# Expert loop of the GNN and mixture-of-experts kernel: the residual add and output hand-off of each block move into the next block's steps, and the token prefetch moves into the last step

A Trainium2 kernel in raw Bass, reviewed for correctness before it was run.

## The reference

~~~python
import numpy as np
import jax
import jax.numpy as jnp
def _softmax(x, axis=-1):
    return jax.nn.softmax(x, axis=axis)
def _gelu(x):
    return jax.nn.gelu(x, approximate=True)
def _silu(x):
    return jax.nn.silu(x)
def _sigmoid(x):
    return jax.nn.sigmoid(x)
def _layernorm(x, axis=-1, eps=1e-05):
    m = jnp.mean(x, axis=axis, keepdims=True)
    v = jnp.var(x, axis=axis, keepdims=True)
    return (x - m) / jnp.sqrt(v + eps)
def _scatter_add(tgt, idx, src, axis=0):
    return tgt.at[idx].add(src)
def _segment_sum(src, seg, n):
    return jax.ops.segment_sum(src, seg, n)
kernel_name = 'mk_gnn_ffn_d1_gnn_r16_0338d9'
def setup_inputs(seed: int=0):
    np.random.seed(seed)
    _w = jnp.asarray
    def _rec_inputs():
        import jax
        import jax.numpy as jnp
        _gk = jax.random.key(seed)
        x = -0.000364 + 1 * jax.random.normal(jax.random.fold_in(_gk, 1), (625, 768), jnp.float32)
        src = jax.random.randint(jax.random.fold_in(_gk, 2), (20000,), 0, 625, jnp.int32)
        dst = jax.random.randint(jax.random.fold_in(_gk, 3), (20000,), 0, 625, jnp.int32)
        _o = jnp.argsort(dst, stable=True)
        src = src[_o]
        dst = dst[_o]
        return (x, src, dst)
    x, src, dst = _rec_inputs()
    def _L0_gnn_setup():
        import jax, jax.numpy as jnp
        import numpy as np
        N_NODES = 1250
        N_EDGES = 10000
        IN_DIM = 768
        HID = 256
        HEADS = 4
        OUT_DIM = 768
        LN_EPS = 1e-05
        def _add_self_loops(edge_index, n):
            loop = jnp.arange(n, dtype=edge_index.dtype)
            return jnp.concatenate([edge_index, jnp.stack([loop, loop])], axis=1)
        def gat_conv(x, edge_index, W, a_src, a_dst, bias, heads, out_ch, concat):
            n = x.shape[0]
            ei = _add_self_loops(edge_index, n)
            src, dst = (ei[0], ei[1])
            xl = (x @ W).reshape(n, heads, out_ch)
            alpha_src = jnp.einsum('nhc,hc->nh', xl, a_src)
            alpha_dst = jnp.einsum('nhc,hc->nh', xl, a_dst)
            e = jax.nn.leaky_relu(alpha_src[src] + alpha_dst[dst], 0.2)
            m = jax.ops.segment_max(e, dst, num_segments=n)
            e = jnp.exp(e - m[dst])
            s = jax.ops.segment_sum(e, dst, num_segments=n)
            alpha = e / (s[dst] + 1e-16)
            msg = xl[src] * alpha[:, :, None]
            out = jax.ops.segment_sum(msg, dst, num_segments=n)
            out = out.reshape(n, heads * out_ch) if concat else out.mean(axis=1)
            return out + bias
        def layer_norm(x, g, b):
            mu = jnp.mean(x, axis=-1, keepdims=True)
            var = jnp.var(x, axis=-1, keepdims=True)
            return (x - mu) * jax.lax.rsqrt(var + LN_EPS) * g + b
        key = jax.random.key(seed)
        ks = jax.random.split(key, 16)
        s = 0.02
        HC = HID * HEADS
        return {'x': jax.random.normal(ks[0], (N_NODES, IN_DIM), jnp.float32), 'edge_index': jax.random.randint(ks[1], (2, N_EDGES), 0, N_NODES, jnp.int64 if jax.config.jax_enable_x64 else jnp.int32), 'W1': jax.random.normal(ks[2], (IN_DIM, HC), jnp.float32) * s, 'a_src1': jax.random.normal(ks[3], (HEADS, HID), jnp.float32) * s, 'a_dst1': jax.random.normal(ks[4], (HEADS, HID), jnp.float32) * s, 'b1': jnp.zeros((HC,), jnp.float32), 'g1': jnp.ones((HC,), jnp.float32), 'be1': jnp.zeros((HC,), jnp.float32), 'Wr1': jax.random.normal(ks[5], (IN_DIM, HC), jnp.float32) * s, 'br1': jnp.zeros((HC,), jnp.float32), 'W2': jax.random.normal(ks[6], (HC, OUT_DIM), jnp.float32) * s, 'a_src2': jax.random.normal(ks[7], (1, OUT_DIM), jnp.float32) * s, 'a_dst2': jax.random.normal(ks[8], (1, OUT_DIM), jnp.float32) * s, 'b2': jnp.zeros((OUT_DIM,), jnp.float32), 'g2': jnp.ones((OUT_DIM,), jnp.float32), 'be2': jnp.zeros((OUT_DIM,), jnp.float32), 'Wr2': jax.random.normal(ks[9], (HC, OUT_DIM), jnp.float32) * s, 'br2': jnp.zeros((OUT_DIM,), jnp.float32)}
    _L0_gnn_all = _L0_gnn_setup()
    _L0_gnn_in = {k: v for k, v in _L0_gnn_all.items() if k in ('W1', 'a_src1', 'a_dst1', 'b1', 'g1', 'be1', 'Wr1', 'br1', 'W2', 'a_src2', 'a_dst2', 'b2', 'g2', 'be2', 'Wr2', 'br2')}
    del _L0_gnn_all
    def _L0_ffn_setup():
        import jax, jax.numpy as jnp
        import numpy as np
        B, T, D = (2, 1024, 768)
        H, HS = (12, 64)
        E, K = (8, 1)
        DF = 4 * D
        EPS = 1e-05
        def _ln(x, g, b):
            mu = jnp.mean(x, axis=-1, keepdims=True)
            var = jnp.mean(jnp.square(x - mu), axis=-1, keepdims=True)
            return (x - mu) * jax.lax.rsqrt(var + EPS) * g + b
        key = jax.random.key(seed)
        ks = jax.random.split(key, 12)
        s = 0.02
        return {'x': jax.random.normal(ks[0], (B, T, D), dtype=jnp.float32), 'ln1_g': jnp.ones((D,), jnp.float32), 'ln1_b': jnp.zeros((D,), jnp.float32), 'ln2_g': jnp.ones((D,), jnp.float32), 'ln2_b': jnp.zeros((D,), jnp.float32), 'Wq': jax.random.normal(ks[1], (H, D, HS), jnp.float32) * s, 'Wk': jax.random.normal(ks[2], (H, D, HS), jnp.float32) * s, 'Wv': jax.random.normal(ks[3], (H, D, HS), jnp.float32) * s, 'Wp': jax.random.normal(ks[4], (D, D), jnp.float32) * s, 'bp': jnp.zeros((D,), jnp.float32), 'Wg': jax.random.normal(ks[5], (D, E), jnp.float32) * s, 'W1': jax.random.normal(ks[6], (E, D, DF), jnp.float32) * s, 'b1': jnp.zeros((E, DF), jnp.float32), 'W2': jax.random.normal(ks[7], (E, DF, D), jnp.float32) * s, 'b2': jnp.zeros((E, D), jnp.float32)}
    _L0_ffn_all = _L0_ffn_setup()
    _L0_ffn_in = {k: v for k, v in _L0_ffn_all.items() if k in ('ln1_g', 'ln1_b', 'ln2_g', 'ln2_b', 'Wq', 'Wk', 'Wv', 'Wp', 'bp', 'Wg', 'W1', 'b1', 'W2', 'b2')}
    del _L0_ffn_all
    return {'x': x, 'src': src, 'dst': dst, 'L0_gnn_W1': _L0_gnn_in['W1'], 'L0_gnn_a_src1': _L0_gnn_in['a_src1'], 'L0_gnn_a_dst1': _L0_gnn_in['a_dst1'], 'L0_gnn_b1': _L0_gnn_in['b1'], 'L0_gnn_g1': _L0_gnn_in['g1'], 'L0_gnn_be1': _L0_gnn_in['be1'], 'L0_gnn_Wr1': _L0_gnn_in['Wr1'], 'L0_gnn_br1': _L0_gnn_in['br1'], 'L0_gnn_W2': _L0_gnn_in['W2'], 'L0_gnn_a_src2': _L0_gnn_in['a_src2'], 'L0_gnn_a_dst2': _L0_gnn_in['a_dst2'], 'L0_gnn_b2': _L0_gnn_in['b2'], 'L0_gnn_g2': _L0_gnn_in['g2'], 'L0_gnn_be2': _L0_gnn_in['be2'], 'L0_gnn_Wr2': _L0_gnn_in['Wr2'], 'L0_gnn_br2': _L0_gnn_in['br2'], 'L0_ffn_ln1_g': _L0_ffn_in['ln1_g'], 'L0_ffn_ln1_b': _L0_ffn_in['ln1_b'], 'L0_ffn_ln2_g': _L0_ffn_in['ln2_g'], 'L0_ffn_ln2_b': _L0_ffn_in['ln2_b'], 'L0_ffn_Wq': _L0_ffn_in['Wq'], 'L0_ffn_Wk': _L0_ffn_in['Wk'], 'L0_ffn_Wv': _L0_ffn_in['Wv'], 'L0_ffn_Wp': _L0_ffn_in['Wp'], 'L0_ffn_bp': _L0_ffn_in['bp'], 'L0_ffn_Wg': _L0_ffn_in['Wg'], 'L0_ffn_W1': _L0_ffn_in['W1'], 'L0_ffn_b1': _L0_ffn_in['b1'], 'L0_ffn_W2': _L0_ffn_in['W2'], 'L0_ffn_b2': _L0_ffn_in['b2']}
def reference(x, src, dst, L0_gnn_W1, L0_gnn_a_src1, L0_gnn_a_dst1, L0_gnn_b1, L0_gnn_g1, L0_gnn_be1, L0_gnn_Wr1, L0_gnn_br1, L0_gnn_W2, L0_gnn_a_src2, L0_gnn_a_dst2, L0_gnn_b2, L0_gnn_g2, L0_gnn_be2, L0_gnn_Wr2, L0_gnn_br2, L0_ffn_ln1_g, L0_ffn_ln1_b, L0_ffn_ln2_g, L0_ffn_ln2_b, L0_ffn_Wq, L0_ffn_Wk, L0_ffn_Wv, L0_ffn_Wp, L0_ffn_bp, L0_ffn_Wg, L0_ffn_W1, L0_ffn_b1, L0_ffn_W2, L0_ffn_b2):
    import jax
    import jax.numpy as jnp
    def _L0_gnn_ref(x, edge_index, W1, a_src1, a_dst1, b1, g1, be1, Wr1, br1, W2, a_src2, a_dst2, b2, g2, be2, Wr2, br2):
        import jax, jax.numpy as jnp
        import numpy as np
        N_NODES = 1250
        N_EDGES = 10000
        IN_DIM = 768
        HID = 256
        HEADS = 4
        OUT_DIM = 768
        LN_EPS = 1e-05
        def _add_self_loops(edge_index, n):
            loop = jnp.arange(n, dtype=edge_index.dtype)
            return jnp.concatenate([edge_index, jnp.stack([loop, loop])], axis=1)
        def gat_conv(x, edge_index, W, a_src, a_dst, bias, heads, out_ch, concat):
            n = x.shape[0]
            ei = _add_self_loops(edge_index, n)
            src, dst = (ei[0], ei[1])
            xl = (x @ W).reshape(n, heads, out_ch)
            alpha_src = jnp.einsum('nhc,hc->nh', xl, a_src)
            alpha_dst = jnp.einsum('nhc,hc->nh', xl, a_dst)
            e = jax.nn.leaky_relu(alpha_src[src] + alpha_dst[dst], 0.2)
            m = jax.ops.segment_max(e, dst, num_segments=n)
            e = jnp.exp(e - m[dst])
            s = jax.ops.segment_sum(e, dst, num_segments=n)
            alpha = e / (s[dst] + 1e-16)
            msg = xl[src] * alpha[:, :, None]
            out = jax.ops.segment_sum(msg, dst, num_segments=n)
            out = out.reshape(n, heads * out_ch) if concat else out.mean(axis=1)
            return out + bias
        def layer_norm(x, g, b):
            mu = jnp.mean(x, axis=-1, keepdims=True)
            var = jnp.var(x, axis=-1, keepdims=True)
            return (x - mu) * jax.lax.rsqrt(var + LN_EPS) * g + b
        h0 = x
        h = gat_conv(x, edge_index, W1, a_src1, a_dst1, b1, HEADS, HID, True)
        h = layer_norm(h, g1, be1)
        h = jax.nn.relu(h)
        h = h + (h0 @ Wr1 + br1)
        h1 = h
        h = gat_conv(h, edge_index, W2, a_src2, a_dst2, b2, 1, OUT_DIM, False)
        h = layer_norm(h, g2, be2)
        h = h + (h1 @ Wr2 + br2)
        return h
    def _L0_ffn_ref(x, ln1_g, ln1_b, ln2_g, ln2_b, Wq, Wk, Wv, Wp, bp, Wg, W1, b1, W2, b2):
        import jax, jax.numpy as jnp
        import numpy as np
        B, T, D = (2, 1024, 768)
        H, HS = (12, 64)
        E, K = (8, 1)
        DF = 4 * D
        EPS = 1e-05
        def _ln(x, g, b):
            mu = jnp.mean(x, axis=-1, keepdims=True)
            var = jnp.mean(jnp.square(x - mu), axis=-1, keepdims=True)
            return (x - mu) * jax.lax.rsqrt(var + EPS) * g + b
        b, t, d = x.shape
        h = _ln(x, ln1_g, ln1_b)
        q = jnp.einsum('btd,hds->bhts', h, Wq)
        k = jnp.einsum('btd,hds->bhts', h, Wk)
        v = jnp.einsum('btd,hds->bhts', h, Wv)
        scores = jnp.einsum('bhts,bhus->bhtu', q, k) * d ** (-0.5)
        causal = jnp.tril(jnp.ones((t, t), dtype=bool))
        scores = jnp.where(causal, scores, -jnp.inf)
        att = jax.nn.softmax(scores, axis=-1)
        out = jnp.einsum('bhtu,bhus->bhts', att, v)
        out = out.transpose(0, 2, 1, 3).reshape(b, t, d)
        x = x + out @ Wp + bp
        h2 = _ln(x, ln2_g, ln2_b).reshape(-1, d)
        gate_logits = h2 @ Wg
        w, sel = jax.lax.top_k(gate_logits, K)
        w = jax.nn.softmax(w.astype(jnp.float32), axis=-1).astype(x.dtype)
        n = h2.shape[0]
        combine = jnp.zeros((n, Wg.shape[1]), x.dtype).at[jnp.arange(n)[:, None], sel].add(w)
        hid = jax.nn.relu(jnp.einsum('nd,edf->enf', h2, W1) + b1[:, None, :])
        y = jnp.einsum('enf,efd->end', hid, W2) + b2[:, None, :]
        moe = jnp.einsum('ne,end->nd', combine, y)
        return x + moe.reshape(b, t, d)
    edge_index = jnp.stack([src, dst])
    x = x + _L0_gnn_ref(_layernorm(x, axis=-1), edge_index, L0_gnn_W1, L0_gnn_a_src1, L0_gnn_a_dst1, L0_gnn_b1, L0_gnn_g1, L0_gnn_be1, L0_gnn_Wr1, L0_gnn_br1, L0_gnn_W2, L0_gnn_a_src2, L0_gnn_a_dst2, L0_gnn_b2, L0_gnn_g2, L0_gnn_be2, L0_gnn_Wr2, L0_gnn_br2)
    x = x + _L0_ffn_ref(_layernorm(x, axis=-1)[None], L0_ffn_ln1_g, L0_ffn_ln1_b, L0_ffn_ln2_g, L0_ffn_ln2_b, L0_ffn_Wq, L0_ffn_Wk, L0_ffn_Wv, L0_ffn_Wp, L0_ffn_bp, L0_ffn_Wg, L0_ffn_W1, L0_ffn_b1, L0_ffn_W2, L0_ffn_b2)[0]
    return x
_drawn_inputs = setup_inputs
def setup_inputs(seed=0):
    import zlib
    import numpy as np
    out = dict(_drawn_inputs(seed))
    spreads = {'L0_gnn_b1': (0.0, 0.1),
     'L0_gnn_g1': (1.0, 0.2),
     'L0_gnn_be1': (0.0, 0.1),
     'L0_gnn_br1': (0.0, 0.1),
     'L0_gnn_b2': (0.0, 0.1),
     'L0_gnn_g2': (1.0, 0.2),
     'L0_gnn_be2': (0.0, 0.1),
     'L0_gnn_br2': (0.0, 0.1),
     'L0_ffn_ln1_g': (1.0, 0.2),
     'L0_ffn_ln1_b': (0.0, 0.1),
     'L0_ffn_ln2_g': (1.0, 0.2),
     'L0_ffn_ln2_b': (0.0, 0.1),
     'L0_ffn_bp': (0.0, 0.1),
     'L0_ffn_b1': (0.0, 0.269),
     'L0_ffn_b2': (0.0, 0.1)}
    factors = {'L0_ffn_Wq': 8.0, 'L0_ffn_Wk': 8.0, 'L0_gnn_a_dst2': 3.244}
    for name, (base, spread) in spreads.items():
        noise = np.random.default_rng([zlib.crc32(name.encode()), seed]).standard_normal(out[name].shape)
        drawn = base * np.exp(spread * noise) if base else spread * noise
        out[name] = jnp.asarray(drawn.astype(out[name].dtype))
    for name, factor in factors.items():
        out[name] = (out[name] * factor).astype(out[name].dtype)
    return out
~~~

## The kernel before

This version passed the check below.

Parts that the change does not touch are left out, as marked.

~~~python
from contextlib import ExitStack
import concourse.bass as bass
from concourse import mybir
F32, F16, I32, U32 = mybir.dt.float32, mybir.dt.float16, mybir.dt.int32, mybir.dt.uint32
ACT = mybir.ActivationFunctionType
ALU = mybir.AluOpType
AX_X = mybir.AxisListType.X
BIG = 1e30
BANK = 512
SLOT = 2 * BANK
SLOTS = 4
def item_plan(T, HEADS, FH, FC):
    plan = [(("edges",), "D"), (("bounds",), "D")]
    plan += [(("x0T", t), "AD"[t % 2]) for t in range(T)]
    for t in range(T):
        plan += [(("xl1", t), "A"), (("count", t), "D")]
    for layer, heads in ((1, HEADS), (2, 1)):
        if layer == 2:
            for t in range(T + 1):
                if t < T:
                    plan.append((("h1T", t), "D"))
                if t >= 1:
# ... lines 23 to 60 left out
def gnn_moe_kernel(nc, x, src, dst, g_W1, g_as1, g_ad1, g_b1, g_g1, g_be1, g_Wr1, g_br1, g_W2, g_as2, g_ad2,
                   g_b2, g_g2, g_be2, g_Wr2, g_br2, ln1_g, ln1_b, ln2_g, ln2_b, Wq, Wk, Wv, Wp, bp, Wg,
                   W1, b1, W2, b2, out):
    N, D = x.shape
    NE = src.shape[0]
    P = 125
    T = N // P
    HEADS, HID = g_as1.shape
    HC = HEADS * HID
    FH, _, HS = Wq.shape
    E, _, DF = W1.shape
    KD, KH = D // 128, HC // 128
    FC = FH * HS // 128
    G, J = 40, NE // (40 * P)
    assert T * P == N and G * J * P == NE and FC * 128 == FH * HS and HS == 64
    SCALE = float(D) ** -0.5
    EPS = 1e-5
    PP, NP = P + 1, N + 1
    C, CW = 6, DF // 6
    CK = CW // 128
    assert CW == BANK and C % 2 == 0
    BR = 128
    NB = T + E - 1
    assert BR * T >= N
    plan = item_plan(T, HEADS, FH, FC)
    item = {name: n for n, (name, _) in enumerate(plan)}
# ... lines 87 to 89 left out
    hs_dram = nc.dram_tensor("sorted_tokens", [(NB + 2) * BR, D], F32, kind="Internal").ap()
    ts_dram = nc.dram_tensor("sorted_totals", [(NB + 2) * BR, D], F32, kind="Internal").ap()
    is_dram = nc.dram_tensor("sorted_ids", [(NB + 2) * BR, 1], I32, kind="Internal").ap()
    NOWHERE = 1 << 20
    with ExitStack() as ctx:
        def sem(name):
            return ctx.enter_context(nc.semaphore(name))
        SW = 6144
        area = ctx.enter_context(nc.sbuf_tensor("area", [128, 6 * SW], F32))
        TW, XW, CWD = KH * (N + 1), T * D, T * N
        low = ctx.enter_context(nc.sbuf_tensor("low", [128, TW + 2 * XW + CWD], F32))
        psum = ctx.enter_context(nc.psum_tensor("psum", [128, SLOTS * SLOT], F32))
# ... lines 102 to 105 left out
        T_ = low[:, 0:TW]
        X_ = low[0:P, TW:TW + XW]
        S_ = low[0:P, TW + XW:TW + 2 * XW]
        C_ = low[0:P, TW + 2 * XW:TW + 2 * XW + CWD]
# ... lines 110 to 119 left out
        SCALE_UP = 64.0
# ... lines 121 to 123 left out
        AHEAD_G = 4
# ... lines 125 to 146 left out
        QW, KW = T * PP // 2, FC * NP // 2
# ... lines 148 to 150 left out
        QT = [[v3(q_places[2 * h + part].bitcast(F16), T) for part in range(2)] for h in range(FH)]
        KT = [v3(A(3, part * KW, KW).bitcast(F16), FC) for part in range(2)]
        Vt = [v3(A(2, part * T * D // 2, T * D // 2, P).bitcast(F16), T) for part in range(2)]
        O = v3(A(0, 0, T * D, P), T)
# ... lines 155 to 158 left out
        ROWS = 5
# ... lines 160 to 169 left out
        RING = 6
        raw = [low[:, at + q * W1W:at + (q + 1) * W1W] for at in (TW, TW + 2 * XW, TW + XW) for q in range(2)]
        assert W1W == W2W and 2 * W1W + D <= XW and 2 * W1W <= CWD
        y_o = low[:, TW + 2 * W1W:TW + 2 * W1W + D]
        xt = T_[:, 0:D]
        turned = v3(xt, KD)
        at_t = [D]
        def carve(n):
# ... lines 178 to 184 left out
        UNITS = [(w, c, q) for s in range(1, C + 2) for w, c in ((1, s - 1), (2, s - 2)) if 0 <= c < C
                 for q in range(2)]
        U = len(UNITS)
# ... lines 188 to 195 left out
        smalls = ctx.enter_context(nc.sbuf_tensor("smalls", [128, 528], F32))
# ... lines 197 to 217 left out
        ids = small(128, 1, dt=U32)
        tab = small(1, 4, NB, dt=I32)
        nblocks = small(1, 1, dt=I32)
        at3 = 4096 + 2 * N + 4 * J * G
        g_i, mm_s, v_b = A(3, at3, 2, G), A(3, at3 + 2, 2, G), A(3, at3 + 4, 2 * T, G)
        first_node, touches = A(3, at3 + 14, T, G), A(3, at3 + 19, T, G)
        vm, rr, ri = A(3, at3 + 24, 1, 2 * T), A(3, at3 + 25, 2 * T, 1), A(3, at3 + 35, 2 * T, 1).bitcast(I32)
        nowhere = A(3, at3 + 45, NB + 2).bitcast(I32)
        assert at3 + 45 + NB + 2 <= SW
        at2 = [5120]
        def scratch(parts, *shape):
# ... lines 229 to 236 left out
        nblk, nblk_sum, start, active, active_sum, order, base8, junk8 = (scratch(P, E) for _ in range(8))
        block_no, match, prod, tab_f = scratch(1, NB), scratch(1, NB, E), scratch(1, NB, E), scratch(1, 4, NB)
        before = A(3, 2 * KW + N + D, PP // 2, P).bitcast(F16)[:, 0:P]
        ones16 = scratch(P, PP // 2).bitcast(F16)[:, 0:P]
# ... lines 241 to 277 left out
        turned_ok = sem("turned_ok")
        xt_in, xt_used, xtT, ht_ok = sem("xt_in"), sem("xt_used"), sem("xtT"), sem("ht_ok")
        hid_mm, hid_cp, hid_tr, hid_relu, hid_used = (sem(n) for n in ("hid_mm", "hid_cp", "hid_tr", "hid_relu", "hid_used"))
        hidhi_ok = sem("hidhi_ok")
        y_cp, y_out, rest_in = sem("y_cp"), sem("y_out"), sem("rest_in")
        tokens_drained, go = sem("tokens_drained"), sem("go")
        ids_scattered, totals_scattered = sem("ids_scattered"), sem("totals_scattered")
# ... lines 285 to 288 left out
        def free(pe, name):
            if item[name] >= SLOTS:
                who, n = emptied[item[name] - SLOTS]
                pe.wait_ge(act_emptied if who == "A" else dve_emptied, n)
        def done(eng, name):
            eng.wait_ge(made, item[name] + 1)
        def was_emptied(eng, name):
            who, n = emptied[item[name]]
            eng.wait_ge(act_emptied if who == "A" else dve_emptied, n)
        def tview(name, k, n, parts=128):
            return v3(place(name, k * 128, parts), k)[:, :, 0:n]
        def bcast(row, parts):
            return bass.AP(tensor=row.tensor, offset=row.offset, ap=[[0, parts], [1, row.shape[0]]])
        def spread(ap, shape, keep):
            steps = [[0, shape[1]], [0, shape[2]]]
            steps[keep - 1] = [1, shape[keep]]
            return bass.AP(tensor=ap.tensor, offset=ap.offset, ap=[[ap.ap[0][0], shape[0]], *steps])
        PARTS = ((0, 0), (0, 1), (1, 0))
        POOL_UNITS = [u for u in range(U) if u % 3 == 2]
        def wait_split(eng, a, u, back_=0):
            mine = POOL_UNITS if u in POOL_UNITS else [k for k in range(U) if k not in POOL_UNITS]
            eng.wait_ge(pool_low_ok if u in POOL_UNITS else dve_low_ok,
                        a * len(mine) + (1 + back_) * len(mine) + mine.index(u) + 1)
        def wait_chunk(eng, a, w, c):
            wait_split(eng, a, unit_of[w, c, 1])
            if (unit_of[w, c, 1] in POOL_UNITS) != (unit_of[w, c, 0] in POOL_UNITS):
                wait_split(eng, a, unit_of[w, c, 0])
        HALVES = (slice(0, 64), slice(64, 128))
        AHEAD, PER_STEP = 3, U // (C + 2)
        assert U % (C + 2) == 0
        def slice_(convert, a, b, k):
            for u in range(k * PER_STEP, (k + 1) * PER_STEP):
                convert(a, b, u)
        def expert_blocks(eng, convert, first_tokens, block_steps, block_end):
            blocks = eng.value_load(nblocks[0:1, 0:1], min_val=1, max_val=NB)
            first_tokens(0)
            for k in range(AHEAD):
                slice_(convert, 0, 0, k)
            with eng.Fori(0, blocks) as b:
                e = eng.value_load(tab[0:1, 0, bass.ds(b, 1)], min_val=0, max_val=E - 1)
                a = eng.value_load(tab[0:1, 1, bass.ds(b, 1)], min_val=0, max_val=E - 1)
                is_first = eng.value_load(tab[0:1, 2, bass.ds(b, 1)], min_val=0, max_val=1)
                new_next = eng.value_load(tab[0:1, 3, bass.ds(b, 1)], min_val=0, max_val=1)
                SPLIT = C + 2 - AHEAD
                with eng.If(is_first > 0):
                    for s_ in range(SPLIT):
                        block_steps(b, e, s_)
                        slice_(convert, a, b, s_ + AHEAD)
                with eng.Else():
                    for s_ in range(SPLIT):
                        block_steps(b, e, s_)
                with eng.If(new_next > 0):
                    for s_ in range(SPLIT, C + 2):
                        block_steps(b, e, s_)
                        slice_(convert, a + 1, b + 1, s_ - SPLIT)
                with eng.Else():
                    for s_ in range(SPLIT, C + 2):
                        block_steps(b, e, s_)
                block_end(b)
        block = ctx.enter_context(nc.Block())
        @block.sync
        def _(sp):
            sp.dma_start(edge_i[:, 0, :], src.rearrange("(g n) -> g n", g=G)).then_inc(edges_in, 16)
            sp.dma_start(edge_i[:, 1, :], dst.rearrange("(g n) -> g n", g=G)).then_inc(edges_in, 16)
            for t in range(T):
                sp.dma_start(tok[:, t, :], x[t * P:(t + 1) * P, :]).then_inc(x_in, 16)
            sp.dma_start(w1_g, g_W1.rearrange("(k p) n -> p k n", p=128)).then_inc(w1g_in, 16)
            sp.dma_start(wr1_g, g_Wr1.rearrange("(k p) n -> p k n", p=128)).then_inc(wr1g_in, 16)
            for r, a in zip(row_a, (g_as1, g_ad1)):
                sp.dma_start(r, bcast(a.rearrange("h c -> (h c)"), P)).then_inc(arows1_in, 16)
            for n, a in (("br1", g_br1), ("b1", g_b1), ("g1", g_g1), ("be1", g_be1)):
                sp.dma_start(row1[n], bcast(a, P)).then_inc(rows1_in, 16)
            for i, a in enumerate((ln1_g, ln1_b, ln2_g, ln2_b)):
                sp.dma_start(cols[:, i, :], a.rearrange("(k p) -> p k", p=128),
                             allow_slow_non_contiguous=True).then_inc(small_in, 16)
            sp.dma_start(wg_s[:, :, :], Wg.rearrange("(k p) e -> p k e", p=128)).then_inc(small_in, 16)
            done(sp, ("count", T - 1))
            sp.dma_start(v3(staged, KH), g_W2.rearrange("(k p) n -> p k n", p=128)).then_inc(w2g_in, 16)
            sp.wait_ge(g_low, 1)
            sp.dma_start(v3(staged, KH), g_Wr2.rearrange("(k p) n -> p k n", p=128)).then_inc(wr2g_in, 16)
            sp.wait_ge(epi_c, T)
            for n, a in (("br2", g_br2), ("b2", g_b2), ("g2", g_g2), ("be2", g_be2)):
                sp.dma_start(row2[n], bcast(a, P)).then_inc(rows2_in, 16)
            for r, a in zip(row_a2, (g_as2, g_ad2)):
                sp.dma_start(r, bcast(a.rearrange("h c -> (h c)"), P)).then_inc(arows2_in, 16)
            def load_heads(whole, W, signal):
                for k in range(KD):
                    sp.dma_start(v3(whole, KD)[:, k, :].rearrange("p (h s) -> p h s", h=FH),
# ... lines 377 to 393 left out
            sp.wait_ge(routed, 1)
            blocks = sp.value_load(nblocks[0:1, 0:1], min_val=1, max_val=NB)
            sp.wait_ge(summed, T)
            with sp.Fori(0, blocks) as b:
                e = sp.value_load(tab[0:1, 0, bass.ds(b, 1)], min_val=0, max_val=E - 1)
                a = sp.value_load(tab[0:1, 1, bass.ds(b, 1)], min_val=0, max_val=E - 1)
                is_first = sp.value_load(tab[0:1, 2, bass.ds(b, 1)], min_val=0, max_val=1)
                with sp.If(is_first > 0):
                    for u, (w, c, q) in enumerate(UNITS):
# ... lines 403 to 408 left out
                        if w == 1:
                            half_chunk = W1[bass.ds(e, 1), q * D // 2:(q + 1) * D // 2, c * CW:(c + 1) * CW]
                        else:
                            half_chunk = W2[bass.ds(e, 1), c * CW + q * CW // 2:c * CW + (q + 1) * CW // 2, :]
                        sp.dma_start(raw_view(u), half_chunk.rearrange("a (k p) n -> p (a k) n", p=128))\
                            .then_inc(raw_in[u % RING], 16)
        @block.gpsimd
        def _(pool):
# ... lines 417 to 436 left out
            zeros = zero16.bitcast(F32)
            zsrc = bass.AP(tensor=zeros.tensor, offset=zeros.offset, ap=[[zeros.ap[0][0], 128], [0, NB + 2], [1, 256]])
            for rows in (hs_dram, ts_dram):
                for c in range(0, D, 256):
                    pool.dma_start(rows.rearrange("(q p) n -> p q n", p=BR)[:, :, c:c + 256],
                                   zsrc).then_inc(padded, 16)
            link(pool.iota(token_id, pattern=[[P, T]], base=0, channel_multiplier=1))
            link(pool.memset(ids, NOWHERE))
            link(pool.memset(nowhere, NOWHERE))
            pool.dma_start(is_dram.rearrange("(p q) n -> p (q n)", p=BR), nowhere).then_inc(padded, 16)
            norms = [0]
            def inverse_root(t0, t1):
# ... lines 449 to 486 left out
            link(pool.affine_select(out=before, in_=before, compare_op=ALU.is_gt, fill=0.0,
                                    base=0, pattern=[[1, P]], channel_multiplier=-1))
            link(pool.memset(zero8, 0.0))
            link(pool.iota(block_no, pattern=[[1, NB]], base=0, channel_multiplier=0, allow_small_or_imprecise_dtypes=True))
            link(pool.iota(iota8, pattern=[[1, E]], base=0, channel_multiplier=0, allow_small_or_imprecise_dtypes=True))
            pool.iota(desc8, pattern=[[-1, E]], base=E, channel_multiplier=0,
                      allow_small_or_imprecise_dtypes=True).then_inc(consts, 1)
            for q in range(2):
                rows = slice(q * KD * D // 2, (q + 1) * KD * D // 2)
                split(wp_in, 32, wp_staged[q], [part[:, rows] for part in wp_parts])
            done(pool, ("OT", 0))
            pool.memset(A(2, 0, T * 64 + D), 0.0).then_inc(zeroed, 1)
            for t in range(T):
                inverse_root(t, t + 1)
            pool.wait_ge(padded, 32 * (D // 256) + 16)
            pool.wait_ge(ln_done["n2"], T)
            pool.wait_ge(routed, 1)
            for t in range(T):
                pool.indirect_dma_start(hs_dram, bass.IndirectOffsetOnAxis(ap=pos_i[:, t:t + 1], axis=0),
                                        n2[:, t, :], None).then_inc(scattered, 16)
            for t in range(T):
                pool.indirect_dma_start(is_dram, bass.IndirectOffsetOnAxis(ap=pos_i[:, t:t + 1], axis=0),
                                        token_id[:, t:t + 1], None).then_inc(ids_scattered, 16)
            was_emptied(pool, ("b2sum", T - 1))
            for t in range(T):
                pool.indirect_dma_start(ts_dram, bass.IndirectOffsetOnAxis(ap=pos_i[:, t:t + 1], axis=0),
                                        total[:, t, :], None).then_inc(totals_scattered, 16)
            pool.wait_ge(scattered, 16 * T)
            pool.wait_ge(summed, T)
            link(pool.memset(y_o, 0.0))
            def low_unit(a, u):
                high_, low_ = unit_parts(u)
                pool.wait_ge(high_ok, a * U + (u + 1))
                pool.tensor_tensor(low_, raw_view(u), high_, ALU.subtract).then_inc(pool_low_ok, 1)
            def send_rows():
                pool.indirect_dma_start(out, bass.IndirectOffsetOnAxis(ap=ids, axis=0), y_o, None,
                                        bounds_check=N - 1, oob_is_err=False).then_inc(y_out, 16)
            pool.sem_inc(pool_low_ok, len(POOL_UNITS))
            blocks = pool.value_load(nblocks[0:1, 0:1], min_val=1, max_val=NB)
            with pool.Fori(0, blocks) as b:
                a = pool.value_load(tab[0:1, 1, bass.ds(b, 1)], min_val=0, max_val=E - 1)
                is_first = pool.value_load(tab[0:1, 2, bass.ds(b, 1)], min_val=0, max_val=1)
                early = AHEAD * PER_STEP
                with pool.If(is_first > 0):
                    for u in POOL_UNITS:
                        if u < early:
                            low_unit(a, u)
                pool.wait_ge(y_cp, b + 1)
                pool.sem_inc(go, 1)
                send_rows()
                with pool.If(is_first > 0):
                    for u in POOL_UNITS:
                        if u >= early:
                            low_unit(a, u)
            blocks = pool.value_load(nblocks[0:1, 0:1], min_val=1, max_val=NB)
            pool.wait_ge(y_cp, blocks + 1)
            pool.sem_inc(go, 1)
            send_rows()
            pool.wait_ge(y_out, blocks * 16 + 16)
            pool.sem_inc(go, 1)
        @block.scalar
        def _(act):
# ... lines 549 to 563 left out
            for d in range(T):
                lo = act.value_load(ri[0:1, 2 * d + 1:2 * d + 2], min_val=0, max_val=G - 1)
                groups = act.value_load(ri[0:1, 2 * d:2 * d + 1], min_val=1, max_val=G)
                if d:
                    done(act, ("count", d - 1))
                act.sem_inc(distance_ok[d], 1)
                act.sem_inc(src_act_ready[d], 1)
                with act.Fori(0, groups) as i:
                    act.wait_ge(src_act_ready[d], i + 1)
                    act.activation(distance[:, 0:N], iota16[:, 0:N], ACT.Abs, scale=-1.0,
                                   bias=eT[:, 0, J - 1, bass.ds(lo + i, 1)]).then_inc(distance_ok[d], 1)
                    act.wait_ge(distance_ok[d], i + 2)
                    act.sem_inc(act_turn, 1)
                    act.wait_ge(oh_used[d], i + 1)
                    act.activation(oh_src[:, bass.ds(i % AHEAD_G * (J * NP) + (J - 1) * NP, N)], distance[:, 0:N],
                                   ACT.Relu, scale=-1.0, bias=ones[0:P, 0:1]).then_inc(src_act_ready[d], 1)
                copy(("xl1", d), xl1[:, d, :], place(("xl1", d), HC, P))
# ... lines 581 to 697 left out
            act.wait_ge(routed, 1)
            act.sem_inc(hid_cp, 2)
            def high_part(a, b, u):
                w, c, q = UNITS[u]
                if c == C - 1:
                    act.wait_ge(scattered, 16 * T)
                if c == 2:
                    done(act, ("b2sum", T - 1))
                act.wait_ge(raw_in[u % RING], a * (U // RING * 16) + (u // RING + 1) * 16)
                act.wait_ge(hid_mm if w == 1 else hid_used, b * C + (c + 1))
                act.activation(unit_parts(u)[0], raw_view(u), ACT.Copy).then_inc(high_ok, 1)
            def tokens_high(b):
                act.wait_ge(turned_ok, b + 1)
                act.wait_ge(hid_mm, b * C + C)
                act.activation(ht[0], turned, ACT.Copy).then_inc(hthi_ok, 1)
            def block_steps(b, e, s_):
                if s_ < C:
                    act.wait_ge(hid_mm, b * C + (C + s_ + 1))
                    act.wait_ge(hid_tr, b * C + (s_ + 1))
                    act.activation(hid[s_ % 2], psum[:, (s_ % 2) * BANK:(s_ % 2 + 1) * BANK],
                                   ACT.Copy).then_inc(hid_cp, 1)
                if s_ == 4:
                    act.wait_ge(ids_scattered, 16 * T)
                    act.wait_ge(totals_scattered, 16 * T)
                    act.wait_ge(y_out, b * 16 + 16)
                    act.dma_start(y_o, ts_dram[bass.ds(b * BR, BR), :]).then_inc(rest_in, 16)
                    act.dma_start(ids, is_dram.bitcast(U32)[bass.ds(b * BR, BR), :]).then_inc(rest_in, 16)
                if 1 <= s_ <= C:
                    c = s_ - 1
                    act.wait_ge(relu_ok, b * C + (c + 1))
                    act.wait_ge(hid_used, b * C + (C + c - 1))
                    act.activation(hidT[c % 2][0], v3(relu, CK), ACT.Copy).then_inc(hidhi_ok, 1)
                if s_ == C:
                    tokens_high(b + 1)
            def block_end(b):
                act.wait_ge(ht_ok, b + 2)
                act.dma_start(xt, hs_dram[bass.ds(b * BR + 2 * BR, BR), :]).then_inc(xt_in, 16)
            act.wait_ge(scattered, 16 * T)
            act.dma_start(xt, hs_dram[0:BR, :]).then_inc(xt_in, 16)
            def first_tokens(b):
                tokens_high(b)
                act.wait_ge(ht_ok, b + 1)
                act.dma_start(xt, hs_dram[BR:2 * BR, :]).then_inc(xt_in, 16)
            expert_blocks(act, high_part, first_tokens, block_steps, block_end)
            blocks = act.value_load(nblocks[0:1, 0:1], min_val=1, max_val=NB)
            act.wait_ge(xt_in, blocks * 16 + 32)
            act.sem_inc(tokens_drained, 1)
        @block.vector
        def _(dve):
            n = [0]
            def link(ins):
                n[0] += 1
                ins.then_inc(step, 1)
                dve.wait_ge(step, n[0])
            last = [-1]
            def emptied_by(name, ins):
                assert plan[item[name]][1] == "D" and item[name] > last[0]
                last[0] = item[name]
                ins.then_inc(dve_emptied, 1)
            norms = [0]
            def variance(view, width, t0=0, t1=T):
                for t in range(t0, t1):
                    for q in range(2):
                        ins = dve.bn_stats(stats[:, t, 6 * q:6 * q + 6], view[:, t, q * width // 2:(q + 1) * width // 2])
                link(ins)
                for t in range(t0, t1):
                    ins = dve.bn_aggr(mv[:, t, :], stats[:, t, :])
                ins.then_inc(var_ok, 1)
                norms[0] += 1
                dve.wait_ge(rstd_ok, norms[0])
            def normal(out_, in_, t):
                return dve.tensor_scalar(out_, in_, mv[:, t, 0:1], rstd[:, t:t + 1], ALU.subtract, ALU.mult)
            dve.wait_ge(edges_in, 32)
# ... lines 771 to 778 left out
            for q in range(2):
                link(dve.tensor_scalar(v3(v_b, T)[:, :, q], touches, g_i[:, q:q + 1], None, ALU.mult))
            dve.sem_inc(bounds_v, 1)
            done(dve, ("edges",))
            dve.tensor_reduce(vm, place(("edges",))[0:2 * T, BANK:BANK + G], AX_X, ALU.max).then_inc(bounds_v, 1)
# ... lines 784 to 812 left out
            for d in range(T):
                lo = dve.value_load(ri[0:1, 2 * d + 1:2 * d + 2], min_val=0, max_val=G - 1)
                groups = dve.value_load(ri[0:1, 2 * d:2 * d + 1], min_val=1, max_val=G)
                columns = iota16[:, P * d:P * d + P]
                columns = bass.AP(tensor=columns.tensor, offset=columns.offset, ap=[columns.ap[0], [0, J], [1, P]])
                with dve.Fori(0, groups) as i:
                    dve.wait_ge(oh_used[d], i + 1)
                    dve.sem_inc(dve_turn, 1)
                    dve.tensor_tensor(v3(oh_dst[:, bass.ds(i % AHEAD_G * (J * 128), J * 128)], J)[:, :, 0:P], columns,
                                      eT[:, 1, :, bass.ds(lo + i, 1)].broadcast_to([P, J, P]), ALU.is_equal)
                    for j in range(J - 1):
                        ins = dve.tensor_scalar(oh_src[:, bass.ds(i % AHEAD_G * (J * NP) + j * NP, N)], iota16[:, 0:N],
                                                eT[:, 0, j, bass.ds(lo + i, 1)], None, ALU.is_equal)
                    ins.then_inc(oh_ready[d], 1)
                attention_values(1, d, HEADS, HID, xl1, row_a)
# ... lines 828 to 1021 left out
            for q in range(1, T):
                link(dve.scalar_tensor_tensor(out=nblk, in0=number, scalar=float(q * BR), in1=nblk,
                                              op0=ALU.is_gt, op1=ALU.add))
            link(dve.tensor_scalar(active, nblk, 0.0, None, ALU.is_gt))
# ... lines 1026 to 1028 left out
            link(dve.tensor_tensor(order, active_sum, active, ALU.subtract))
            link(dve.tensor_scalar(base8, start, float(BR), None, ALU.mult))
            for t in range(T):
                link(dve.tensor_tensor(cum[:, t, :], cum[:, t, :], base8, ALU.add))
# ... lines 1033 to 1035 left out
            def over(ap, keep):
                return spread(ap, (1, NB, E), keep)
            link(dve.tensor_tensor(match, over(block_no, 1), over(start, 2), ALU.is_ge))
            link(dve.tensor_tensor(prod, over(block_no, 1), over(nblk_sum, 2), ALU.is_lt))
# ... lines 1040 to 1045 left out
            link(dve.tensor_reduce(tab_f[:, 2, :], prod, AX_X, ALU.add))
            link(dve.tensor_copy(tab_f[:, 3, NB - 1:NB], zero8[0:1, 0:1]))
            link(dve.tensor_copy(tab_f[:, 3, 0:NB - 1], tab_f[:, 2, 1:NB]))
            link(dve.tensor_copy(tab, tab_f))
            dve.tensor_copy(nblocks, nblk_sum[0:1, E - 1:E]).then_inc(routed, 1)
            done(dve, ("selT",))
            emptied_by(("selT",), dve.tensor_copy(v3(selT, T)[0:E, :, 0:P], tview(("selT",), T, P, E)))
            for t in range(T):
                done(dve, ("b2sum", t))
                dve.wait_ge(summed, T)
                emptied_by(("b2sum", t), dve.tensor_tensor(total[:, t, :], place(("b2sum", t), D, P), total[:, t, :], ALU.add))
            dve.sem_inc(hid_relu, 2)
            dve.sem_inc(dve_low_ok, U - len(POOL_UNITS))
            def low_part(a, b, u):
                if u not in POOL_UNITS:
                    high_, low_ = unit_parts(u)
                    dve.wait_ge(high_ok, a * U + (u + 1))
                    dve.tensor_tensor(low_, raw_view(u), high_, ALU.subtract).then_inc(dve_low_ok, 1)
            def turn_in(b):
                dve.wait_ge(xt_used, b + 1)
                for k in range(KD):
                    ins = dve.tensor_scalar(turned[:, k, :], psum[:, 6 * BANK + k * BR:6 * BANK + (k + 1) * BR],
                                            cols[:, 2, k:k + 1], cols[:, 3, k:k + 1], ALU.mult, ALU.add)
                ins.then_inc(turned_ok, 1)
            def tokens_low(b):
                dve.wait_ge(hthi_ok, b + 1)
                dve.tensor_tensor(ht[1], turned, ht[0], ALU.subtract).then_inc(ht_ok, 1)
            def first_tokens(b):
                turn_in(b)
                tokens_low(b)
            def block_steps(b, e, s_):
                if s_ == 3:
                    turn_in(b + 1)
                if 1 <= s_ <= C:
                    c = s_ - 1
                    dve.wait_ge(hid_tr, b * C + (c + 3))
                    dve.wait_ge(hidhi_ok, b * C + (c + 1))
                    dve.wait_ge(hid_relu, b * C + (c + 2))
                    for j in range(CK):
                        ins = dve.tensor_scalar(
                            relu[:, j * BR:(j + 1) * BR], psum[:, (2 + c % 2) * BANK + j * BR:(2 + c % 2) * BANK + (j + 1) * BR],
                            b1T[:, bass.ds(e * (C * CK) + (c * CK + j), 1)], 0.0, ALU.add, ALU.max)
                    ins.then_inc(relu_ok, 1)
                    dve.wait_ge(hidhi_ok, b * C + (c + 2))
                    dve.tensor_tensor(hidT[c % 2][1], v3(relu, CK), hidT[c % 2][0],
                                      ALU.subtract).then_inc(hid_relu, 1)
                    if c == C - 1:
                        tokens_low(b + 1)
            def block_end(b):
                dve.wait_ge(hid_used, b * C + 2 * C)
                dve.wait_ge(rest_in, b * 32 + 32)
                dve.tensor_tensor(v3(y_o, 2), v3(psum[:, 4 * BANK:6 * BANK], 2)[:, :, 0:D // 2], v3(y_o, 2),
                                  ALU.add).then_inc(y_cp, 1)
            dve.sem_inc(hidhi_ok, 1)
            dve.sem_inc(y_cp, 1)
            expert_blocks(dve, low_part, first_tokens, block_steps, block_end)
        @block.tensor
        def _(pe):
            def turn(name, k, tile):
                free(pe, name)
                w = tile.shape[-1] // k
                parts = tile.shape[0]
                for q in range(k):
                    ins = pe.transpose(place(name)[0:w, q * 128:q * 128 + parts], tile[:, q * w:(q + 1) * w],
                                       ident[0:parts, 0:parts])
                ins.then_inc(made, 1)
            def product(name, k, left, right, width, parts):
                free(pe, name)
                at = 0
                while at < width:
                    w = min(BANK, width - at)
                    for q in range(k):
                        ins = pe.matmul(place(name)[0:parts, at:at + w], left(q), right(q)[:, at:at + w],
                                        start=(q == 0), stop=(q == k - 1))
                    at += w
                ins.then_inc(made, 1)
            pe.wait_ge(bounds_v, 1)
            out_e = place(("edges",))
            for a in range(2):
                for j in range(J):
                    pe.transpose(out_e[0:P, (a * J + j) * G:(a * J + j + 1) * G], edge_f[:, a, P * j:P * j + P],
                                 ident[0:G, 0:G])
            pe.transpose(out_e[0:2 * T, BANK:BANK + G], v_b, ident[0:G, 0:G]).then_inc(made, 1)
            pe.wait_ge(bounds_v, 2)
            pe.transpose(place(("bounds",))[0:1, 0:2 * T], vm, ident[0:2 * T, 0:2 * T]).then_inc(made, 1)
# ... lines 1131 to 1137 left out
            for d in range(T):
                pe.sem_inc(oh_used[d], AHEAD_G)
                product(("xl1", d), KD, lambda k: aT6[:, k, d * P:(d + 1) * P], lambda k: w1_g[:, k, :], HC, P)
                groups = pe.value_load(ri[0:1, 2 * d:2 * d + 1], min_val=1, max_val=G)
                free(pe, ("count", d))
                low_, high = place(("count", d))[0:P, 0:BANK], place(("count", d))[0:P, BANK:N]
                pe.matmul(low_, zero16[:, 0:P], zero16[:, 0:BANK], start=True, stop=False)
                pe.matmul(high, zero16[:, 0:P], zero16[:, 0:N - BANK], start=True, stop=False)
                with pe.Fori(0, groups) as i:
                    pe.wait_ge(oh_ready[d], i + 1)
                    pe.wait_ge(src_act_ready[d], i + 2)
                    for j in range(J):
                        targets = oh_dst[:, bass.ds(i % AHEAD_G * (J * 128) + j * 128, P)]
                        at = i % AHEAD_G * (J * NP) + j * NP
                        pe.matmul(low_, targets, oh_src[:, bass.ds(at, BANK)], start=False, stop=False)
                        ins = pe.matmul(high, targets, oh_src[:, bass.ds(at + BANK, N - BANK)], start=False, stop=False)
                    ins.then_inc(oh_used[d], 1)
                pe.matmul(low_, zero16[:, 0:P], zero16[:, 0:BANK], start=False, stop=True)
# ... lines 1156 to 1267 left out
            pe.wait_ge(routed, 1)
            blocks = pe.value_load(nblocks[0:1, 0:1], min_val=1, max_val=NB)
            pe.sem_inc(hid_tr, 2)
            pe.sem_inc(hid_mm, C)
            pe.sem_inc(hid_used, C)
            def turn_tokens(b):
                pe.wait_ge(xt_in, b * 16 + 16)
                for k in range(KD):
                    ins = pe.transpose(psum[:, 6 * BANK + k * BR:6 * BANK + (k + 1) * BR],
                                       xt[:, k * 128:(k + 1) * 128], ident)
                ins.then_inc(xt_used, 1)
            turn_tokens(0)
            with pe.Fori(0, blocks) as b:
                a = pe.value_load(tab[0:1, 1, bass.ds(b, 1)], min_val=0, max_val=E - 1)
                def first_product(c):
                    if c == 0:
                        pe.wait_ge(ht_ok, b + 1)
                    wait_chunk(pe, a, 1, c)
                    pe.wait_ge(hid_cp, b * C + (c + 1))
# ... lines 1287 to 1292 left out
                def turn_hidden(c):
                    pe.wait_ge(hid_cp, b * C + (c + 3))
                    pe.wait_ge(hid_relu, b * C + (c + 1))
                    for j in range(CK):
                        ins = pe.transpose(psum[:, (2 + c % 2) * BANK + j * BR:(2 + c % 2) * BANK + (j + 1) * BR],
                                           hid[c % 2][:, j * 128:(j + 1) * 128], ident)
                    ins.then_inc(hid_tr, 1)
                def second_product(c):
                    wait_chunk(pe, a, 2, c)
                    pe.wait_ge(hid_relu, b * C + (c + 3))
                    if c == 0:
                        pe.wait_ge(y_cp, b + 1)
                    for j in range(CK):
                        for x_, w_ in PARTS:
                            for q in range(2):
                                ins = pe.matmul(psum[:, (4 + q) * BANK:(4 + q) * BANK + D // 2],
# ... lines 1309 to 1311 left out
                                                stop=(c == C - 1 and j == CK - 1 and x_ == 1))
                    ins.then_inc(hid_used, 1)
                for s_ in range(C + 2):
                    if s_ < C:
# ... lines 1316 to 1322 left out
_INS = ['x', 'src', 'dst', 'L0_gnn_W1', 'L0_gnn_a_src1', 'L0_gnn_a_dst1', 'L0_gnn_b1', 'L0_gnn_g1', 'L0_gnn_be1',
# ... lines 1324 to 1327 left out
_OUTS = [((625, 768), 'float32')]
def kernel(**inputs):
# ... lines 1330 to 1335 left out
    for name in _INS:
        a = _np.ascontiguousarray(inputs[name])
        arrays[f"in_{name}_dram"] = a
        args.append(nc.dram_tensor(f"in_{name}_dram", a.shape, _mybir.dt.from_np(a.dtype), kind="ExternalInput").ap())
    for i, (shape, dtype) in enumerate(_OUTS):
        dt = _mybir.dt.from_np(_np.dtype(dtype))
        args.append(nc.dram_tensor(f"out_{i}_dram", shape, dt, kind="ExternalOutput").ap())
# ... lines 1343 to 1347 left out
~~~

## The change

The change removes the per-block epilogue, so that the Vector engine no longer stalls at the end of a block until the last second product is done. `add_rest(b)` now runs at step 1 of block `b` and finishes block `b - 1`; one more call after the loop finishes the last block. The zero fill of `y_o` gives `rest_in` its first 32 counts, so trip 0 follows the same path as every other trip, and its rows go to ids set to `NOWHERE`. The Scalar engine issues the next token load in step `C + 1`, ahead of the last slice of weight conversion.

~~~diff
--- before.py
+++ after.py
@@ -318,9 +318,9 @@
         assert U % (C + 2) == 0
         def slice_(convert, a, b, k):
             for u in range(k * PER_STEP, (k + 1) * PER_STEP):
                 convert(a, b, u)
-        def expert_blocks(eng, convert, first_tokens, block_steps, block_end):
+        def expert_blocks(eng, convert, first_tokens, block_steps):
             blocks = eng.value_load(nblocks[0:1, 0:1], min_val=1, max_val=NB)
             first_tokens(0)
             for k in range(AHEAD):
                 slice_(convert, 0, 0, k)
@@ -343,9 +343,8 @@
                         slice_(convert, a + 1, b + 1, s_ - SPLIT)
                 with eng.Else():
                     for s_ in range(SPLIT, C + 2):
                         block_steps(b, e, s_)
-                block_end(b)
         block = ctx.enter_context(nc.Block())
         @block.sync
         def _(sp):
             sp.dma_start(edge_i[:, 0, :], src.rearrange("(g n) -> g n", g=G)).then_inc(edges_in, 16)
@@ -512,9 +511,9 @@
                 pool.indirect_dma_start(ts_dram, bass.IndirectOffsetOnAxis(ap=pos_i[:, t:t + 1], axis=0),
                                         total[:, t, :], None).then_inc(totals_scattered, 16)
             pool.wait_ge(scattered, 16 * T)
             pool.wait_ge(summed, T)
-            link(pool.memset(y_o, 0.0))
+            pool.memset(y_o, 0.0).then_inc(rest_in, 32)
             def low_unit(a, u):
                 high_, low_ = unit_parts(u)
                 pool.wait_ge(high_ok, a * U + (u + 1))
                 pool.tensor_tensor(low_, raw_view(u), high_, ALU.subtract).then_inc(pool_low_ok, 1)
@@ -728,18 +727,18 @@
                     act.wait_ge(hid_used, b * C + (C + c - 1))
                     act.activation(hidT[c % 2][0], v3(relu, CK), ACT.Copy).then_inc(hidhi_ok, 1)
                 if s_ == C:
                     tokens_high(b + 1)
-            def block_end(b):
-                act.wait_ge(ht_ok, b + 2)
-                act.dma_start(xt, hs_dram[bass.ds(b * BR + 2 * BR, BR), :]).then_inc(xt_in, 16)
+                if s_ == C + 1:
+                    act.wait_ge(ht_ok, b + 2)
+                    act.dma_start(xt, hs_dram[bass.ds(b * BR + 2 * BR, BR), :]).then_inc(xt_in, 16)
             act.wait_ge(scattered, 16 * T)
             act.dma_start(xt, hs_dram[0:BR, :]).then_inc(xt_in, 16)
             def first_tokens(b):
                 tokens_high(b)
                 act.wait_ge(ht_ok, b + 1)
                 act.dma_start(xt, hs_dram[BR:2 * BR, :]).then_inc(xt_in, 16)
-            expert_blocks(act, high_part, first_tokens, block_steps, block_end)
+            expert_blocks(act, high_part, first_tokens, block_steps)
             blocks = act.value_load(nblocks[0:1, 0:1], min_val=1, max_val=NB)
             act.wait_ge(xt_in, blocks * 16 + 32)
             act.sem_inc(tokens_drained, 1)
         @block.vector
@@ -1075,8 +1074,10 @@
                 tokens_low(b)
             def block_steps(b, e, s_):
                 if s_ == 3:
                     turn_in(b + 1)
+                if s_ == 1:
+                    add_rest(b)
                 if 1 <= s_ <= C:
                     c = s_ - 1
                     dve.wait_ge(hid_tr, b * C + (c + 3))
                     dve.wait_ge(hidhi_ok, b * C + (c + 1))
@@ -1090,16 +1091,17 @@
                     dve.tensor_tensor(hidT[c % 2][1], v3(relu, CK), hidT[c % 2][0],
                                       ALU.subtract).then_inc(hid_relu, 1)
                     if c == C - 1:
                         tokens_low(b + 1)
-            def block_end(b):
-                dve.wait_ge(hid_used, b * C + 2 * C)
+            def add_rest(b):
+                dve.wait_ge(hid_used, b * C + C)
                 dve.wait_ge(rest_in, b * 32 + 32)
                 dve.tensor_tensor(v3(y_o, 2), v3(psum[:, 4 * BANK:6 * BANK], 2)[:, :, 0:D // 2], v3(y_o, 2),
                                   ALU.add).then_inc(y_cp, 1)
             dve.sem_inc(hidhi_ok, 1)
-            dve.sem_inc(y_cp, 1)
-            expert_blocks(dve, low_part, first_tokens, block_steps, block_end)
+            expert_blocks(dve, low_part, first_tokens, block_steps)
+            blocks = dve.value_load(nblocks[0:1, 0:1], min_val=1, max_val=NB)
+            add_rest(blocks)
         @block.tensor
         def _(pe):
             def turn(name, k, tile):
                 free(pe, name)
~~~

## The check

The check is the build for the chip, then a run in the instruction-level simulator with its race detector on. The run must end, and the outputs must be finite and agree with the reference within bounds. The ways it can end:

A. it passes
B. a data race: two accesses to the same memory (SBUF, PSUM or DRAM) that nothing orders, a PSUM bank conflict among them
C. a semaphore race: a wait that different increments can meet, or an increment or clear that is not ordered with a wait and can change what the wait sees
D. deadlock or hang: instructions wait on each other for ever, whether the build finds the cycle, the simulator stops, or the run times out
E. NaN or inf turns up in an output or on the way
F. wrong values: finite, but they differ from the reference by more than the check allows
G. a read of memory that was never written or still holds another tile's data, or an access out of bounds
H. the build refuses the kernel: no space, an operand or instruction that the hardware rules do not allow, or a check of the builder such as low-precision accumulation
I. the chip stops the program with an error

## The review, before the run

**`y_cp` counts.** The preset `dve.sem_inc(y_cp, 1)` is gone. `add_rest(0)` supplies that count, and the call after the loop brings the total to `blocks + 1`. Pool waits for `b + 1` in trip `b` and `blocks + 1` at the end, and PE waits for `b + 1` before `second_product(0)`. These agree.

**`rest_in` counts.** The memset adds 32, and the two DMAs of each block add 32. `add_rest(b)` waits for `b * 32 + 32`, which is the memset plus `b` complete pairs. The first DMA follows `y_out >= 16`, which follows `add_rest(0)`, so compute and DMA increments never overlap. An increment of 32 on a compute instruction, on a semaphore that DMAs also use, is unusual and carries a small build risk.

**`hid_used`.** It is preset to `C`. `b * C + C` therefore means that all six second products of block `b - 1` are done. At `b = 0` the preset alone meets the wait.

**`y_o` and `ids`.** The order is DVE add, `y_cp`, Pool send, `y_out >= b * 16 + 16`, ACT reload at step 4, `rest_in`, next add. Every edge is a quoted wait. Dropping `link` on the memset is safe, because DVE waits on `rest_in` before touching `y_o` and Pool's send follows `y_cp`.

**Deadlock.**
- Pool now gets `y_cp` only at DVE step 1, after DVE has converted units 9 and 10. Their raw slots (ring of 6) held units 3 and 4, which DVE has already converted. Unit 11 needs unit 5, which Pool does among its early units 2, 5 and 8.
- Block `b - 1`'s last product needs nothing from DVE's step 1 of block `b`.
- ACT's `ht_ok >= b + 2` in step 7 needs `tokens_low(b + 1)`, done in DVE step 6. That in turn needs ACT's step 6, not the slice now placed after the load.

**`xt`.** The prefetch keeps its wait, address and count, so moving it ahead of the last slice is harmless.

**PSUM banks 4 and 5, steady state.** DVE reads after `hid_used`, and PE overwrites only after `y_cp >= b + 1`. Banks 0–3 and 6–7 are separate. At trip 0, earlier users of these banks are ordered through `xt_used` and `hthi_ok`.

**PSUM banks 4 and 5, trip 0 contents.** This deserves the least trust. `add_rest(0)` runs before any second product and reads columns 0:384 of both banks on all 128 partitions. The old code read them only after block 0's products had written exactly that area.

What is there now is left over from slot 2 (slot columns 0:1024). The visible earlier writers leave holes:
- Products such as `xl1`, `count` and `b2sum` write `P = 125` partitions.
- Feature-major transposes write 128 partitions, but only columns `q * 128:q * 128 + parts` with `parts = 125`.
- A 128-partition product of width `N = 625`, if one falls in this slot, ends at column 624.

On partitions 125–127, slot columns 637–639, 765–767 and 893–895 therefore appear never to be written, and all lie inside the read range 512:896. No PSUM clear is visible; one in the omitted lines would close this.

The simulator gives unwritten memory NaN. Adding NaN to the zeros in `y_o` yields NaN in the result of this `tensor_tensor`. The rows would not reach `out`, because `ids` are all `NOWHERE` with `bounds_check=N - 1`, and step 4 overwrites `y_o`. The output would thus be right, but a finiteness check on instruction results would stop at this add. If unwritten reads are reported as such, the same fault counts as G.

**Numerics.** Each real block computes the same sum as before. Shapes and dtypes of the add are unchanged.

A 27%, B 3%, C 3%, D 4%, E 45%, F 2%, G 12%, H 4%, I 0%

Forecast: E

## The result

The version read memory that it had not written, or went out of bounds.

~~~text
RuntimeError: Attempt to read data for psum tensor psum (id: 1) accessed memory that's partially uninitialized
~~~

## The repair

A later version passed the same check. Against the failing version:

~~~diff
--- before.py
+++ after.py
@@ -1092,18 +1092,20 @@
                                       ALU.subtract).then_inc(hid_relu, 1)
                     if c == C - 1:
                         tokens_low(b + 1)
             def add_rest(b):
                 dve.wait_ge(hid_used, b * C + C)
                 dve.wait_ge(rest_in, b * 32 + 32)
                 dve.tensor_tensor(v3(y_o, 2), v3(psum[:, 4 * BANK:6 * BANK], 2)[:, :, 0:D // 2], v3(y_o, 2),
                                   ALU.add).then_inc(y_cp, 1)
             dve.sem_inc(hidhi_ok, 1)
+            was_emptied(dve, ("b2sum", T - 1))
+            dve.memset(psum[:, 4 * BANK:6 * BANK], 0.0)
             expert_blocks(dve, low_part, first_tokens, block_steps)
             blocks = dve.value_load(nblocks[0:1, 0:1], min_val=1, max_val=NB)
             add_rest(blocks)
         @block.tensor
         def _(pe):
             def turn(name, k, tile):
                 free(pe, name)
                 w = tile.shape[-1] // k
                 parts = tile.shape[0]
~~~

## Why

**The fault.** The change moved the read of the second-product banks ahead of their first write.

In the version before, `block_end(b)` waited with `dve.wait_ge(hid_used, b * C + 2 * C)`. With the preset `pe.sem_inc(hid_used, C)` and `C = 6`, trip 0 waited for 12, so all six second products of block 0 had finished. They write `psum[:, (4 + q) * BANK:(4 + q) * BANK + D // 2]` on all 128 partitions, which is the area the add reads.

After the change, `block_steps` calls `add_rest(b)` at `s_ == 1`, and the wait is `dve.wait_ge(hid_used, b * C + C)`. In trip 0 that is 6, which the preset alone supplies. The other wait asks for 32 on `rest_in`, and `pool.memset(y_o, 0.0).then_inc(rest_in, 32)` supplies it.

A late Vector engine cannot rescue this order. `second_product(0)` of trip 0 waits for `y_cp >= 1`. The preset `dve.sem_inc(y_cp, 1)` was removed, so only `add_rest(0)` can give that count. The first add therefore always reads columns 0:384 of banks 4 and 5 before any second product exists.

Those banks are the third of the four PSUM slots, so they hold what earlier phases left. The products over nodes visible in the code, such as `("b2sum", t)` with `place(("b2sum", t), D, P)`, use 125 partitions. `turn` writes only `q * 128:q * 128 + parts` of each 128 columns. The add reads 128 partitions. A mostly written area with holes fits the tool's words: "accessed memory that's partially uninitialized". In later trips the wait does cover the previous block's products, so only the call with `b = 0` fits.

**The repair.** `dve.memset(psum[:, 4 * BANK:6 * BANK], 0.0)` removes the fault. It writes both banks on every partition before `expert_blocks`, earlier on the same engine than `add_rest(0)`, with the instructions and waits of `first_tokens(0)` between them. The first add becomes zero plus zero. PE cannot overwrite the banks before that, because of the `y_cp` wait.

This gives the read defined contents; the checker is not bypassed. It does not restore a missing result: the first add is a dummy whose rows go to `ids` set to `NOWHERE`, and `send_rows` drops them through `bounds_check=N - 1` with `oob_is_err=False`.

`was_emptied(dve, ("b2sum", T - 1))` makes the memset wait until the last `b2sum` read has completed, since an earlier tile may still be in these banks. It initialises nothing.

The repair leaves everything else alone. The increment of 32 on `rest_in`, the unlinked `y_o` memset, the moved `xt` load and the new `y_cp` counts are all in the version that passed.

**Not settled.** The message names neither the instruction nor the bytes. Lines that place tiles and write PSUM are left out, so the exact holes are inference. Whether the memset would pass without the added wait, or over only the columns read, is not shown by any run here.

## On a chip

Probably no harm to the output: the Trainium skill's "PSUM — Partial Sum Buffer" page says that nothing resets PSUM data within a process, so the add would read leftovers from earlier work, or the 0.0 that the page gives for the first kernel in a fresh process. By the code shown, that sum goes only to out-of-range ids, and the step-4 load replaces `y_o` before block 0's result is added. This rests on that page and the code; no chip run is shown.

## The review in hindsight

The review named the cause and the place. It called trip 0's contents of banks 4 and 5 the part that "deserves the least trust" and worked out holes on partitions 125–127. It then chose another letter: E at 45%, with G at 12%.

The step that went wrong is "a finiteness check on instruction results would stop at this add." It assumed that the simulator lets the read through as NaN and objects only to the sum. The read is refused before any arithmetic. The review's own finding, an area read on 128 partitions but written on 125, was already the description of an unwritten read. It had also shown that no NaN could reach `out`, which left only the "on the way" part of E.

The review saw the fallback and wrote "the same fault counts as G", but weighted it low. Its exact columns, such as 637–639, remain plausible and unconfirmed. It stated the bad order, that `add_rest(0)` runs before any second product, and it had noted that `add_rest(0)` now supplies the first `y_cp` count, but it did not tie that order to the removed preset.

## What to carry to other kernels

When a loop's epilogue moves into the next trip, trip 0 runs it once on nothing: list every operand of that dummy call and find who wrote each byte. Preset semaphores satisfy the wait but put no data in the buffer; here `y_o` was zeroed and the PSUM operand was not. Leftover data counts as written only where an earlier write covered the same partitions and columns, and a result that is thrown away does not excuse the read.
